# A change to a kernel

A Trainium2 kernel in Tile. Each change is traced through the code before it is run; then its result is given, and at the end why.

## The inputs

From the reference program:

~~~python
kernel_name = 'mk_prb_d2_jaxref_r8_3d2618'
~~~

The reference program's inputs, by name, type and shape:

~~~text
L0_attn_x: float32 [16, 512, 128]
L0_attn_wq_w: float32 [128, 128]
L0_attn_wk_w: float32 [128, 128]
L0_attn_wv_w: float32 [128, 128]
L0_attn_q_norm_w: float32 [128]
L0_attn_k_norm_w: float32 [128]
L0_attn_alpha_w: float32 [1, 8192]
L0_attn_theta_w: float32 [1, 8192]
L0_attn_eta_w: float32 [1, 8192]
L0_attn_mem_w0: float32 [256, 128]
L0_attn_mem_w1: float32 [128, 256]
L0_attn_mem_ln_w: float32 [128]
L0_ffn_conv_w: float32 [128, 128, 3]
L0_ffn_conv_b: float32 [128]
L0_ffn_wqkv: float32 [384, 128]
L0_ffn_bqkv: float32 [384]
L0_ffn_wo: float32 [128, 128]
L0_ffn_bo: float32 [128]
L0_ffn_ln1_g: float32 [128]
L0_ffn_ln1_b: float32 [128]
L0_ffn_gate_w: float32 [128, 8]
L0_ffn_gate_b: float32 [8]
L0_ffn_w1: float32 [8, 128, 512]
L0_ffn_b1: float32 [8, 512]
L0_ffn_w2: float32 [8, 512, 128]
L0_ffn_b2: float32 [8, 128]
L0_ffn_ln2_g: float32 [128]
L0_ffn_ln2_b: float32 [128]
L1_attn_Wqkv_w: float32 [384, 128]
L1_attn_Wqkv_b: float32 [384]
L1_attn_conv_w: float32 [128, 128, 3]
L1_attn_conv_b: float32 [128]
L1_attn_out_w: float32 [128, 128]
L1_attn_out_b: float32 [128]
L1_ffn_gate_weight: float32 [32, 128]
L1_ffn_gate_up_proj: float32 [32, 192, 128]
L1_ffn_down_proj: float32 [32, 128, 96]
~~~

## The kernel

This version passes the check below. Parts that the changes do not touch are left out, as marked.

~~~python
from contextlib import ExitStack
import numpy as np
import concourse.bass as bass
import concourse.tile as tile
from concourse import mybir
from concourse._compat import with_exitstack
F32 = mybir.dt.float32
I32 = mybir.dt.int32
FR = mybir.dt.float32r
BF = mybir.dt.bfloat16
AF = mybir.ActivationFunctionType
ALU = mybir.AluOpType
AX = mybir.AxisListType
P = 128
B, S, D = 16, 512, 128
N = B * S
TB = S // P
CHUNK = 64
NC = S // CHUNK
INTER = 256
HEADS, DH = 16, 8
NG = 4
# ... lines 23 to 25 left out
NTILE = N // P
BASE_LR = 0.01
SCALE = 1.0 / float(np.sqrt(DH))
BIG = 3.0e38
XW = D + EXP1
ROWSA = ["qn", "kn", "mln", "g1", "b1n", "bv0", "bo0"]
ROWSB = ["g2", "b2n", "bv1", "bo1"]
COLS = {"cb0": 0, "bq0": 1, "bk0": 2, "bq1": 3, "bk1": 4, "cb1": 5, "iota": 6, "fb": 7}
NCOLS = 7 + EXP0 * 4
CONST = {"ident": 128, "ones": 128}
CONST0 = {"selp": 128, "mjc": 64, "mc": 8, "w3": 192}
CONST1 = {"tri": 128, "caus": 128, "eoff": 32}
PA = {"wq": 128, "wk": 128, "wv": 128, "mem": 512, "w1T": 256}
PB = {"cw": 384, "wq": 128, "wk": 128, "wv": 128, "wo": 128}
PD = {"wq": 128, "wk": 128, "wv": 128, "cw": 384, "wo": 128, "gw": 32}
def offsets(table):
    out, at = {}, 0
    for name, width in table.items():
        out[name] = (at, at + width)
        at += width
    return out, at
class Pack:
    def __init__(self, t, table):
        self.t, (self.at, _) = t, offsets(table)
    def __call__(self, name):
        lo, hi = self.at[name]
        return self.t[:, lo:hi]
def bc(ap, axis, n):
    u = ap.unsqueeze(axis)
    shape = list(u.shape)
    shape[axis] = n
    return u.to_broadcast(shape)
@with_exitstack
def network(ctx: ExitStack, tc: tile.TileContext, a, out):
    nc = tc.nc
    PSUM = bass.MemoryType.PSUM
    const = ctx.enter_context(tc.tile_pool(name="const", bufs=1))
    dram = ctx.enter_context(tc.tile_pool(name="dram", bufs=1, space=bass.MemoryType.DRAM))
    sm = ctx.enter_context(tc.tile_pool(name="sm", bufs=4))
    acc = dram.tile([N + P, D], F32, name="acc")
    ao = dram.tile([B, P, TB, D], F32, name="ao")
    x1d = dram.tile([2, B, P, S], F32, name="x1d")
    xw = dram.tile([N, XW], F32, name="xw")
    xt = dram.tile([2, B, P, S], F32, name="xt")
    ctab = dram.tile([EXP1 * NTILE, P], F32, name="ctab")
    zrow = dram.tile([2, NH, S], F32, name="zrow")
    rowd = {n: [dram.tile([NT8, 2, 32, S], F32, name=f"{n}{i}") for i in range(3)] for n in ("rq", "rk", "r2")}
    tops = [dram.tile([16, S], F32, name=f"top{i}") for i in range(4)]
# ... lines 74 to 78 left out
    def load(pool, name, shape):
        t = pool.tile(shape, F32, bufs=1, name="sb_" + name)
        nc.sync.dma_start(t, a[name])
        return t
    def load_rows(pool, name, names):
        t = pool.tile([P, len(names) * D], F32, bufs=1, name="sb_" + name)
        nc.sync.dma_start(t, a[name].partition_broadcast(P))
        return {n: t[:, i * D : (i + 1) * D] for i, n in enumerate(names)}
    C = Pack(load(const, "const", [P, sum(CONST.values())]), CONST)
    ident, ones = C("ident"), C("ones")
    cols = load(const, "cols", [P, NCOLS])
    gw0 = load(const, "gw0", [P, EXP0])
    eb2 = load(const, "eb2", [EXP0, D])
    nhalf = const.tile([P, 8], F32, name="nhalf")
    nc.gpsimd.memset(nhalf, -0.5)
    phalf = const.tile([P, 1], F32, name="phalf")
    nc.gpsimd.memset(phalf, 0.5)
    totT = const.tile([EXP1, NTILE], F32, name="totT")
    row = load_rows(const, "rowsC", ["gb"])
    def col(name, i=0):
        k = COLS[name] + i
        return cols[:, k : k + 1]
    pools, done = {}, set()
    def after(*marks):
        while not all(m in done for m in marks):
            yield
    def work(name):
        return pools["ps"].tile([P, 512], F32, tag="work", bufs=pools["work"], name=name)
    def toks(ap):
        return ap.rearrange("p (t d) -> p t d", d=P)
    def flat(ap):
        return ap.rearrange("p t d -> p (t d)")
    def mm(o, lhsT, rhs, start=True, stop=True):
        nc.tensor.matmul(o, lhsT=lhsT, rhs=rhs, start=start, stop=stop)
    def rsqrt(dst, src, scale, eps, n):
        t = sm.tile([P, n], F32, tag="rs_t", name="rs_t")
        nc.gpsimd.tensor_scalar(t, src, scale, eps, ALU.mult, ALU.add)
        nc.gpsimd.tensor_tensor(dst, t, nhalf[:, :n], ALU.pow)
    def moments(src, out):
        st = sm.tile([P, TB, 6], F32, tag="ln_st", name="ln_st")
        mv = sm.tile([P, TB, 2], F32, tag="ln_mv", name="ln_mv")
        rs = sm.tile([P, TB], F32, tag="ln_rs", name="ln_rs")
        for t in range(TB):
            nc.vector.bn_stats(st[:, t, :], src[:, t, :])
            nc.vector.bn_aggr(mv[:, t, :], st[:, t, :])
            if t == 1:
                yield
        rsqrt(rs, mv[:, :, 1], 1.0, 1e-5, TB)
        out.append((mv, rs))
        yield
    def layernorm(dst, src, gain=None, shift=None):
        got = []
        yield from moments(src, got)
        mv, rs = got[0]
        for t in range(TB):
            nc.gpsimd.tensor_scalar(
                dst[:, t, :], src[:, t, :], mv[:, t, 0:1], rs[:, t : t + 1], ALU.subtract, ALU.mult
            )
            if t % 2 == 1:
                yield
        if gain is not None:
            nc.gpsimd.tensor_tensor(dst, dst, bc(gain, 1, TB), ALU.mult)
            yield
            nc.gpsimd.tensor_tensor(dst, dst, bc(shift, 1, TB), ALU.add)
            yield
    def turn4(src, name="tp"):
        tp = work(name)
        for t in range(4):
            nc.tensor.transpose(tp[:, t * P : (t + 1) * P], src(t), ident)
        return tp
    def transpose_tokens(dst, src):
        nc.scalar.copy(dst, turn4(lambda t: src[:, t, :]))
    def rms_rows(dst, y, n, pool):
        ss = sm.tile([P, n], F32, tag="ss", name="ss")
        for t in range(n):
            sq = pool.tile([P, D], F32, tag="junk", name="sq")
            nc.scalar.activation(sq, y[:, t, :], AF.Square, accum_out=ss[:, t : t + 1])
        rsqrt(dst, ss, 1.0 / D, 1e-6, n)
    def idle(n):
        for _ in range(n):
            yield
    class Turns:
        def __init__(self, stages):
            self.stages, self.live, self.turn = stages, [], 0
        def run(self, until=None):
            while (self.stages or self.live) and (until is None or not until()):
                self.live += [x[1:] for x in self.stages if x[0] <= self.turn]
                self.stages = [x for x in self.stages if x[0] > self.turn]
                self.live.sort(key=lambda x: x[0])
                self.live = [x for x in self.live if next(x[1], StopIteration) is not StopIteration]
                self.turn += 1
    def padded_values(pool, i):
        vp = pool.tile([P, TB, HEADS, 32], F32, bufs=1, name=f"vp{i}")
        nc.gpsimd.memset(vp, 0.0)
        for j in range(2):
            nc.gpsimd.memset(
                vp.rearrange("p t (b j) x -> p (t b) j x", j=2)[:, :, j, 16 * j + DH : 16 * j + DH + 1], 1.0
            )
        return vp
    def key_rows(pool, i):
        kx = pool.tile([P, NH, S], FR, bufs=1, name=f"kx{i}")
        nc.gpsimd.memset(kx.bitcast(F32), 1.0)
        return kx
    def split_rows(att, p, bias, order, dst):
        hi = att.tile([P, S], FR, tag="hi", bufs=1, name="hi")
        lo = att.tile([P, S], FR, tag="lo", bufs=1, name="lo")
        nc.scalar.activation(hi, p, AF.Identity, bias=bias)
        yield
        nc.vector.scalar_tensor_tensor(lo, p, bias, hi.bitcast(F32), ALU.add, ALU.subtract)
        at = dst.rearrange("t r (d j) s -> j (t r d) s", j=4)
        for j in range(4):
            nc.sync.dma_start(at[j], (hi, lo)[order[j]].bitcast(F32))
        yield
    def project_values(w, bias, src, vp):
        pv = work("pv")
        for t in range(TB):
            mm(pv[:, t * P : (t + 1) * P], src[:, t * P : (t + 1) * P], w)
        yield
        v = vp.rearrange("p t (b j) x -> p t b j x", j=2)
        src = pv.rearrange("p (t b j x) -> p t b j x", t=TB, j=2, x=DH)
        b8 = bias.rearrange("p (b j x) -> p b j x", j=2, x=DH)
        for j in range(2):
            nc.vector.tensor_tensor(
                v[:, :, :, j, 16 * j : 16 * j + DH], src[:, :, :, j, :], bc(b8[:, :, j, :], 1, TB), ALU.add
            )
        yield
    def widths(causal):
        for i in range(TB):
            n = S if not causal else S - i * P
            per = {S: 1, 3 * P: 1, 2 * P: 2, P: 4}[n]
            for t in range(0, NH, per):
                yield i, n, per, t
    def rows_in(pool, kx, c, src_q, src_k):
        q = pool.tile([P, NH, S], FR, tag="qx", bufs=pools["qx"], name="qx")
        for r in range(2):
            for dst, src in ((q, src_q), (kx, src_k)):
                nc.sync.dma_start(
                    dst[64 * r : 64 * r + 32, :, :].bitcast(F32),
                    src[NH * c : NH * c + NH, r].rearrange("t x s -> x t s"),
                )
            nc.sync.dma_start(q[64 * r + 32 : 64 * r + 34, :, :].bitcast(F32), zrow)
        return q
    ntop = [0]
    def largest(att, q, k, causal):
        nm = att.tile([P, TB, 2, NH], F32, tag="nm", name="nm")
        for i, n, per, t in widths(causal):
            qt = TB - 1 - i
            s = pools["ps"].tile([P, 2, 512], F32, tag="p1", bufs=pools["p1"], name="s1")
            sv = s[:, :, 0 : per * n].rearrange("p r (i n) -> p r i n", i=per)
            for u in range(per):
                for r in range(2):
                    rr = slice(64 * r, 64 * r + 34)
                    mm(sv[:, r, u, :], q[rr, t + u, qt * P : (qt + 1) * P], k[rr, t + u, :n])
            if causal:
                for r in range(2):
                    dg = sv[:, r, :, n - P : n]
                    nc.vector.tensor_tensor(dg, dg, bc(row["caus"], 1, per), ALU.add)
            nc.vector.tensor_reduce(nm[:, qt, :, t : t + per], sv, AX.X, ALU.max, negate=True)
            yield
        mp = att.tile([P, TB, 2, 2, NH], F32, tag="mp", name="mp")
        nc.vector.tensor_copy(mp[:, :, :, 0, :].bitcast(FR), nm)
        nc.vector.tensor_tensor(mp[:, :, :, 1, :].bitcast(FR), nm, mp[:, :, :, 0, :], ALU.subtract)
        yield
        tp = work("tpm")[0:16, :]
        for t in range(TB):
            nc.tensor.transpose(tp[:, t * P : (t + 1) * P], mp[:, t].rearrange("p r i x -> p (r i x)"), ident)
        m = att.tile([16, S], FR, tag="m", bufs=1, name="m")
        nc.scalar.copy(m, tp)
        at = tops[ntop[0] % 4]
        ntop[0] += 1
        nc.sync.dma_start(at, m.bitcast(F32))
        for r in range(2):
            nc.sync.dma_start(
                q[64 * r + 32 : 64 * r + 34, :, :].bitcast(F32),
                at[8 * r : 8 * r + 8, :].rearrange("(i t) s -> i t s", t=NH),
            )
        yield
    def weighted(att, q, k, vp, c, causal, cn):
        cnv = cn.rearrange("p t (a c j d) -> p (t a) c j d", c=2, j=2, d=DH)
        old, later = [], []
        pc = pools["ps"].tile([P, 512], F32, tag="ctx", bufs=1, name="pc")
        def values(heads):
            for kt, n, t, r, e in heads:
                g = 2 * (t % 2) + r
                j = t // 2
                mm(
                    pc[32 * g : 32 * g + 32, S - n :], vp[:, kt, 4 * g + 2 * c + j, :], e,
                    start=(kt == 0 and j == 0), stop=(kt == TB - 1 and j == 1),
                )
            if kt == TB - 1 and t == NH - 1:
                cs = att.tile([P, S], F32, tag="cs", bufs=1, name="cs")
                nc.scalar.copy(cs, pc)
                later.append(cs)
        def tail(n):
            for _ in range(n):
                if len(old) >= 4:
                    values([old.pop(0) for _ in range(4)])
        for kt, n, per, t in widths(causal):
            s = pools["ps"].tile([P, 2, 512], F32, tag="p2", bufs=pools["p2"], name="s2")
            sv = s[:, :, 0 : per * n].rearrange("p r (i n) -> p r i n", i=per)
            for u in range(per):
                for r in range(2):
                    rr = slice(64 * r, 64 * r + 34)
                    mm(sv[:, r, u, :], k[rr, t + u, kt * P : (kt + 1) * P], q[rr, t + u, S - n :])
            tail(2)
            e = att.tile([P, 2, 512], F32, tag="e", bufs=pools["e"], name="e")
            nc.scalar.activation(e[:, :, 0 : per * n], s[:, :, 0 : per * n], AF.Exp, scale=SCALE)
            ev = e[:, :, 0 : per * n].rearrange("p r (i n) -> p r i n", i=per)
            if causal:
                for r in range(2):
                    nc.gpsimd.affine_select(
                        out=ev[:, r, :, 0:P], in_=ev[:, r, :, 0:P], pattern=[[0, per], [1, P]],
                        compare_op=ALU.is_ge, fill=0.0, base=0, channel_multiplier=-1,
                    )
            for u in range(per):
                for r in range(2):
                    old.append((kt, n, t + u, r, ev[:, r, u, :]))
            yield
        while old:
            tail(1)
            yield
        cs = later[0]
        tp = turn4(lambda t: cs[:, t * P : (t + 1) * P], "tpc")
        yield
        tv = tp.rearrange("p (b j x) -> p b j x", j=2, x=16)
        rec = sm.tile([P, TB * NG, 2], F32, tag="rec", name="rec")
        nc.vector.reciprocal(rec, tv[:, :, :, DH])
        nc.vector.tensor_tensor(cnv[:, :, c], tv[:, :, :, 0:DH], bc(rec, 3, DH), ALU.mult)
        yield
    def conv(o, w, src):
        mm(o, w(1), src, stop=False)
        mm(o[:, 1:S], w(0), src[:, 0 : S - 1], start=False, stop=False)
        mm(o[:, 0 : S - 1], w(2), src[:, 1:S], start=False)
    def ffn(ff, b, slots):
        yield from after(("x1", b))
        ac = ff.tile([P, TB, D], F32, tag="x1", bufs=1, name="ac")
        nc.sync.dma_start(flat(ac), x1d[0, b])
        x1T = ff.tile([P, S], F32, tag="x1T", bufs=1, name="x1T")
        nc.sync.dma_start(x1T, x1d[1, b])
        w1, w2 = {}, {}
        def fetch1(e):
            w1[e] = ff.tile([P, DFF], F32, tag="ew1", bufs=2, name="ew1")
            nc.sync.dma_start(w1[e], a["ew1"][:, e, :])
        def fetch2(e):
            w2[e] = ff.tile([P, 4, D], F32, tag="ew2", bufs=2, name="ew2")
            nc.sync.dma_start(w2[e], a["ew2"][:, e])
# ... lines 325 to 327 left out
        pr = sm.tile([P, TB, EXP0], F32, tag="pr", bufs=2, name="pr")
        prT = ff.tile([EXP0, S], F32, tag="prT", bufs=1, name="prT")
        def gate():
# ... lines 331 to 334 left out
            mx = sm.tile([P, TB], F32, tag="mx", name="mx")
            nc.vector.tensor_tensor(pr, pgt, bc(row["gb"][:, 0:EXP0], 1, TB), ALU.add)
            nc.vector.tensor_reduce(mx, pr, AX.X, ALU.max)
            nc.vector.tensor_tensor(pr, pr, bc(mx, 2, EXP0), ALU.subtract)
            yield
            nc.scalar.activation(pr, pr, AF.Exp)
            yield
            sp = sm.tile([P, TB], F32, tag="sp", name="sp")
# ... lines 343 to 347 left out
            for t in range(TB):
                nc.tensor.transpose(ptp[0:EXP0, t * P : (t + 1) * P], pr[:, t, :], ident)
            nc.scalar.copy(prT, ptp[0:EXP0, :])
            yield from idle(2)
            pb2 = toks(work("pb2"))
            for t in range(TB):
                mm(pb2[:, t, :], prT[:, t * P : (t + 1) * P], eb2)
            y = ff.tile([P, TB, D], F32, tag="y", bufs=2, name="y")
            nc.scalar.copy(flat(y), flat(pb2))
            nc.gpsimd.tensor_tensor(ac, ac, y, ALU.add)
            yield
        hs, pye = {}, [None]
        def first(i):
            e, f = divmod(i, 4)
            if e + 1 < EXP0 and f < 2:
                (fetch1, fetch2)[f](e + 1)
            ph = work("phe")
            mm(ph, w1[e][:, f * P : (f + 1) * P], x1T)
            hs[i] = ff.tile([P, S], F32, tag="hTe", bufs=3, name="hTe")
            nc.scalar.activation(hs[i], ph, AF.Relu, bias=col("fb", i))
        def second(i):
# ... lines 369 to 372 left out
            for t in range(TB):
                nc.tensor.matmul(
                    pye[0][:, t, :], lhsT=h[:, t * P : (t + 1) * P], rhs=w2[e][:, f, :],
                    start=(f == 0 and t == 0), stop=(f == 3), skip_group_check=True,
                )
            if f == 3:
                y = ff.tile([P, TB, D], F32, tag="y", bufs=2, name="y")
# ... lines 380 to 384 left out
        for i in range(1, n):
            units += [(first, i), (second, i - 1)]
        units.append((second, n - 1))
        gating, at = gate(), 0
        for turn in range(slots):
            while at < len(units) and at * slots < (turn + 1) * len(units):
                units[at][0](units[at][1])
                at += 1
# ... lines 393 to 395 left out
        nc.sync.dma_start(x1d[0, b], flat(ac))
        done.add(("ffn", b))
        yield
    ORDERED = {mybir.EngineType.PE}
    NT = B // 2
    stage = ExitStack()
    st = stage.enter_context(tc.tile_pool(name="state", bufs=1))
    A = Pack(load(st, "pa", [P, sum(PA.values())]), PA)
    row.update(load_rows(st, "rowsA", ROWSA))
    for n in ("wq", "wk", "wv"):
        nc.scalar.mul(A(n), A(n), 0.5)
    th = st.tile([P, NT, NC], F32, name="th")
    gates = st.tile([P, 2, NC], F32, name="gates")
    beta = st.tile([P, NC], F32, name="beta")
# ... lines 410 to 414 left out
    surp = st.tile([P, 2 * INTER], F32, name="surp")
    nc.gpsimd.memset(surp, 0.0)
    sln = st.tile([P, D], F32, name="sln")
    nc.gpsimd.memset(sln, 0.0)
    def logistic(ap):
        nc.vector.tensor_scalar(ap, ap, 0.5, 0.5, ALU.mult, ALU.add)
    with tc.tile_pool(name="p0", bufs=3) as p0, tc.tile_pool(name="p01", bufs=1) as p01, \
            tc.tile_pool(name="ps0", bufs=2, space=PSUM) as ps0:
        pools.update(ps=ps0, work=4)
        zero = p01.tile([P, D], F32, name="zero")
        nc.gpsimd.memset(zero, 0.0)
# ... lines 426 to 428 left out
        xnT = p01.tile([P, N], F32, name="xnT")
        for b in range(B):
            xb = p0.tile([P, TB, D], F32, tag="xb", name="xb")
            nc.sync.dma_start(xb, x_b[b])
            xn = p0.tile([P, TB, D], F32, tag="xn", name="xn")
            got = []
            for _ in moments(xb, got):
                pass
            (mv, rs), = got
            for t in range(TB):
                nc.vector.tensor_scalar(
# ... lines 440 to 448 left out
        g3 = p01.tile([P, 3], F32, name="g3")
        nc.vector.tensor_copy(g3, pg[:, 0:3])
        gr = p01.tile([P, 80], F32, name="gr")
# ... lines 452 to 465 left out
    s1 = stage.enter_context(tc.tile_pool(name="scan", bufs=1))
    att = stage.enter_context(tc.tile_pool(name="attA", bufs=2))
    fa = stage.enter_context(tc.tile_pool(name="fa", bufs=2))
    ffa = stage.enter_context(tc.tile_pool(name="ffa", bufs=1))
    psA = stage.enter_context(tc.tile_pool(name="psA", bufs=2, space=PSUM))
    stage.enter_context(tc.manual_schedule(engines=ORDERED))
    pools.update(ps=psA, p1=1, p2=1, work=3, qx=3, e=3)
    Wt = Pack(load(fa, "pb", [P, sum(PB.values())]), PB)
    vps = [padded_values(fa, i) for i in range(2)]
    kxs = [key_rows(fa, i) for i in range(3)]
    def silu_half(dst, lhs, w):
        p = work("pj")
        for t in range(4):
            mm(p[:, t * D : (t + 1) * D], lhs(t), w)
        nc.scalar.activation(dst, p, AF.Tanh)
        yield
        nc.vector.scalar_tensor_tensor(dst, dst, 1.0, p, ALU.add, ALU.mult)
        yield
    def side(*parts):
        going, parts = [], list(parts)
        while parts or going:
            if parts:
                going.append(parts.pop(0))
            going = [g for g in going if next(g, StopIteration) is not StopIteration]
            yield
    def tokens_of(c):
        xc = s1.tile([P, B, CHUNK], F32, tag="gy", name="xc")
        nc.sync.dma_start(xc, xt[0].rearrange("b p (c t) -> c p b t", t=CHUNK)[c])
        return xc.rearrange("p b t -> p (b t)")
    def scan():
        xc = tokens_of(0)
        yield from idle(2)
        for c in range(NC):
            es = s1.tile([P, 2 * INTER + D], F32, tag="es", name="es")
            eb = s1.tile([P, 2 * INTER + D], F32, tag="eb", name="eb")
# ... lines 501 to 504 left out
            ln2 = sm.tile([P, D], F32, tag="ln2", bufs=2, name="ln2")
            nc.gpsimd.tensor_tensor(ln2, ln, ln, ALU.mult)
            k = s1.tile([P, NT, D], F32, tag="k", name="k")
            v = s1.tile([P, NT, D], F32, tag="v", name="v")
            def half(dst, w, q):
                return silu_half(
                    flat(dst[:, 4 * q : 4 * q + 4, :]),
                    lambda t: xc[:, (4 * q + t) * P : (4 * q + t + 1) * P], A(w),
                )
            yield from side(half(k, "wk", 0), half(k, "wk", 1), half(v, "wv", 0), half(v, "wv", 1))
            rk = sm.tile([P, NT], F32, tag="r_k", name="r_k")
# ... lines 516 to 521 left out
            kT = s1.tile([P, NT * P], F32, tag="kT", name="kT")
            for q in range(2):
                nc.scalar.copy(kT[:, q * S : (q + 1) * S], turn4(lambda t: k[:, 4 * q + t, :]))
                yield
            h = s1.tile([P, NT, INTER], F32, tag="h", name="h")
            ds = s1.tile([P, NT, INTER], F32, tag="ds", name="ds")
            def hidden(q):
# ... lines 529 to 532 left out
                sg = s1.tile([P, 2, INTER], F32, tag="sg", bufs=2, name="sg")
# ... lines 534 to 542 left out
            hT = s1.tile([P, 2, NT * P], F32, tag="hT", name="hT")
            for q in range(2):
                for i in range(2):
                    tp = turn4(lambda t: h[:, 4 * q + t, i * P : (i + 1) * P])
                    nc.scalar.copy(hT[:, i, q * S : (q + 1) * S], tp)
                    yield
            ry = sm.tile([P, NT], F32, tag="r_y", name="r_y")
            yh = s1.tile([P, NT, D], F32, tag="yh", name="yh")
            def read(q):
# ... lines 552 to 558 left out
                half = slice(4 * q, 4 * q + 4)
                nc.scalar.copy(yh[:, half, :], py)
                rms_rows(ry[:, half], yh[:, half, :], 4, s1)
                yield from idle(3)
# ... lines 563 to 565 left out
            gy = s1.tile([P, NT, D], F32, tag="gy", name="gy")
            nc.gpsimd.tensor_tensor(gy, yh, bc(ln, 1, NT), ALU.mult)
            nc.gpsimd.tensor_tensor(gy, gy, kv, ALU.add)
            g2 = s1.tile([P, 2, NT, D], F32, tag="hT", name="g2")
# ... lines 570 to 580 left out
            m = sm.tile([P, NT], F32, tag="m", name="m")
# ... lines 582 to 587 left out
            tr = sm.tile([P, NT], F32, tag="tr", name="tr")
# ... lines 589 to 594 left out
            dyT = s1.tile([P, NT * P], F32, tag="kT", name="dyT")
            for q in range(2):
                nc.scalar.copy(dyT[:, q * S : (q + 1) * S], turn4(lambda t: dy[:, 4 * q + t, :]))
                yield
            def back(q):
                pp = work("pdh").rearrange("p (t i) -> p t i", i=INTER)
                for t in range(2):
                    mm(pp[:, t, :], dyT[:, (2 * q + t) * P : (2 * q + t + 1) * P], w1)
                dq = ds[:, 2 * q : 2 * q + 2, :]
                yield
                nc.vector.tensor_tensor(dq, dq, pp, ALU.mult)
                yield
            yield from side(*[back(q) for q in range(4)])
            pgr = work("pgr")
            for q in range(4):
# ... lines 610 to 619 left out
            n2 = sm.tile([P, 2], F32, tag="n2", name="n2")
            junk = s1.tile([P, 2 * INTER], F32, tag="sg", bufs=2, name="junk")
            nc.scalar.activation(junk, pgr, AF.Square, accum_out=n2[:, 0:1])
            nc.scalar.activation(junk[:, 0:D], pln, AF.Square, accum_out=n2[:, 1:2])
            gsb = s1.tile([P, 2 * INTER + D], F32, tag="gsb", name="gsb")
            nc.scalar.copy(gsb[:, 0 : 2 * INTER], pgr)
            nc.scalar.copy(gsb[:, 2 * INTER :], pln)
            yield
            n1 = sm.tile([P, 1], F32, tag="n1", name="n1")
# ... lines 629 to 632 left out
            cl = sm.tile([P, 1], F32, tag="cl", name="cl")
            nc.scalar.copy(cl, pn)
            nc.gpsimd.tensor_tensor(cl, cl, phalf, ALU.pow)
            nc.gpsimd.tensor_scalar(cl, cl, 1e-6, None, ALU.add)
# ... lines 637 to 644 left out
            for i in range(2):
                nc.tensor.transpose(pw[:, i * P : (i + 1) * P], w1[:, i * P : (i + 1) * P], ident)
            nc.scalar.copy(w1T.rearrange("p i o -> p (i o)"), pw)
            yield
        live, b = [], 0
        while live or b < B:
            if b < B:
                live.append(readout(b))
                b += 1
            for _ in range(6):
                live = [g for g in live if next(g, StopIteration) is not StopIteration]
                yield
    def readout(b):
        xb = s1.tile([P, TB, D], F32, tag=("k", "v", "es")[b % 3], name="xb")
        nc.sync.dma_start(xb, x_b[b])
        xT = s1.tile([P, S], F32, tag=("hT", "kT")[b % 2], name="xTr")
        nc.sync.dma_start(xT, xt[0, b])
        yield from idle(2)
        q = s1.tile([P, TB, D], F32, tag=("yh", "eb", "gy")[b % 3], name="rq")
        yield from silu_half(flat(q), lambda t: xT[:, t * P : (t + 1) * P], A("wq"))
        rq = sm.tile([P, TB], F32, tag="r_q", name="r_q")
# ... lines 666 to 669 left out
        qT = s1.tile([P, S], F32, tag="sg", bufs=2, name="qT")
        transpose_tokens(qT, q)
        yield from idle(1)
        hT = s1.tile([P, 2, S], F32, tag=("h", "ds")[b % 2], name="hTq")
        def hidden(i):
            pp = work("ppq")
            mm(pp, w0T[:, i * P : (i + 1) * P], qT)
            nc.scalar.activation(hT[:, i, :], pp, AF.Tanh, scale=0.5)
            nc.scalar.activation(hT[:, i, :], hT[:, i, :], AF.Copy, scale=0.5, bias=0.5)
            yield
            nc.vector.tensor_tensor(hT[:, i, :], hT[:, i, :], pp, ALU.mult)
            yield
        yield from side(hidden(0), hidden(1))
        py = toks(work("pyq"))
# ... lines 684 to 686 left out
        ry = sm.tile([P, TB], F32, tag="r_yq", name="r_yq")
        y = s1.tile([P, TB, D], F32, tag="gsb", name="yq")
        nc.scalar.copy(y, py)
        rms_rows(ry, y, TB, s1)
        yield from idle(3)
# ... lines 692 to 697 left out
    live = {}
    def front0(b):
        z = live[b] = {"vp": vps[b % 2]}
        xT = fa.tile([P, S], F32, tag="st", bufs=2, name="xT")
        nc.sync.dma_start(xT, xt[0, b])
# ... lines 703 to 705 left out
        xcT = z["xcT"] = fa.tile([P, S], F32, tag="xcT", bufs=3, name="xcT")
# ... lines 707 to 713 left out
        yield from idle(6)
        yield from project_values(Wt("wv"), row["bv0"], xcT, z["vp"])
    def tops0(b, c):
        z = live[b]
        z["k", c] = kxs[(2 * b + c) % 3]
        z["q", c] = rows_in(att, z["k", c], c, z["rq"], z["rk"])
        yield from idle(3)
        yield from largest(att, z["q", c], z["k", c], False)
    def back0(b, c):
        z = live[b]
        if c == 0:
            z["cn"] = att.tile([P, TB, D], F32, tag="cn", name="cn")
        yield from weighted(att, z["q", c], z["k", c], z["vp"], c, False, z["cn"])
    def post0(b):
        z = live.pop(b)
        xcT, cn = z["xcT"], z["cn"]
        cT = fa.tile([P, S], F32, tag="st", bufs=2, name="cT")
        transpose_tokens(cT, cn)
        yield from idle(2)
        po = toks(work("po"))
        for t in range(TB):
            tk = slice(t * P, (t + 1) * P)
            mm(po[:, t, :], cT[:, tk], Wt("wo"), stop=False)
            mm(po[:, t, :], xcT[:, tk], ident, start=False)
        x1 = fa.tile([P, TB, D], F32, tag="x1", bufs=1, name="x1")
        yield
        nc.vector.tensor_tensor(x1, po, bc(row["bo0"], 1, TB), ALU.add)
        yield
        yield from layernorm(x1, x1, row["g1"], row["b1n"])
        nc.sync.dma_start(x1d[0, b], flat(x1))
        yield from idle(4)
        x1T = fa.tile([P, S], F32, tag="st", bufs=2, name="x1T")
        transpose_tokens(x1T, x1)
        nc.sync.dma_start(x1d[1, b], x1T)
        done.add(("x1", b))
        yield
    TA, FA, EARLY = 32, 73, 6
    def early():
        for b in range(EARLY):
            yield from ffn(ffa, b, FA)
    Turns(
        [(0, 3, scan()), (75, 2, early())]
        + [(b * TA, 4, front0(b)) for b in range(B)]
        + [(b * TA + 10 + 16 * c, 0, tops0(b, c)) for b in range(B) for c in range(2)]
        + [(b * TA + 37 + 16 * c, 1, back0(b, c)) for b in range(B) for c in range(2)]
        + [(b * TA + 75, 4, post0(b)) for b in range(B)]
    ).run()
    stage.close()
    stage = ExitStack()
    l1 = stage.enter_context(tc.tile_pool(name="l1", bufs=2))
    mw = stage.enter_context(tc.tile_pool(name="mow", bufs=1))
    psB = stage.enter_context(tc.tile_pool(name="psB", bufs=2, space=PSUM))
    stage.enter_context(tc.manual_schedule(engines=ORDERED))
    att = l1
    pools.update(ps=psB, p1=1, p2=1, work=3, qx=4, e=4)
    D1 = Pack(load(l1, "pd", [P, sum(PD.values())]), PD)
    C1 = Pack(load(l1, "const1", [P, sum(CONST1.values())]), CONST1)
    row.update(load_rows(l1, "rowsB", ROWSB), caus=C1("caus"), tri=C1("tri"))
    vps = [padded_values(l1, i) for i in range(3)]
    kxs = [key_rows(l1, i) for i in range(4)]
    experts = ExitStack()
    ff = experts.enter_context(tc.tile_pool(name="ff", bufs=2))
    def middle(b):
        yield from after(("ffn", b))
        ac = ff.tile([P, TB, D], F32, tag="am", name="am")
        nc.sync.dma_start(flat(ac), x1d[0, b])
        xa = ff.tile([P, TB, D], F32, tag="st", bufs=4, name="xa")
        nc.sync.dma_start(xa, acc_b[b])
        x2 = ff.tile([P, TB, D], F32, tag="st", bufs=4, name="x2")
        yield from idle(2)
        yield from layernorm(x2, ac, row["g2"], row["b2n"])
        nc.gpsimd.tensor_tensor(x2, x2, xa, ALU.add)
        nc.sync.dma_start(acc_b[b], x2)
        yield from idle(3)
        xwt = ff.tile([P, TB, XW], F32, tag="xwt", bufs=1, name="xwt")
        xn2 = xwt[:, :, 0:D]
        yield from layernorm(xn2, x2)
        yield from idle(3)
        xT = ff.tile([P, S], F32, tag="st", bufs=4, name="xT2")
        transpose_tokens(xT, xn2)
        nc.sync.dma_start(xt[1, b], xT)
        done.add(("x2", b))
        yield from idle(2)
        prl = work("prl")[:, 0 : TB * EXP1].rearrange("p (t e) -> p t e", e=EXP1)
# ... lines 798 to 800 left out
        lg = sm.tile([P, TB, EXP1], F32, tag="lg", name="lg")
        nc.vector.tensor_copy(lg, prl)
        t8 = sm.tile([P, TB, TOPK], F32, tag="t8", name="t8")
        lr = sm.tile([P, TB, EXP1], F32, tag="lr", name="lr")
        for t in range(TB):
            nc.vector.max(t8[:, t, :], lg[:, t, :])
            nc.vector.match_replace(lr[:, t, :], t8[:, t, :], lg[:, t, :], -BIG)
            if t == 1:
# ... lines 809 to 811 left out
        nc.vector.tensor_tensor(lg, lg, bc(t8[:, :, 0], 2, EXP1), ALU.subtract)
        yield
        nc.scalar.activation(lg, lg, AF.Exp)
        pct = work("pct")[0:EXP1, :]
        for t in range(TB):
            mm(pct[:, t * P : (t + 1) * P], lr[:, t, :], row["tri"])
        ct = ff.tile([EXP1, TB, P], F32, tag="st", bufs=4, name="ct")
        nc.scalar.copy(ct.rearrange("e t n -> e (t n)"), pct)
        nc.sync.dma_start(ctab_v[:, b * TB : (b + 1) * TB, :], ct)
        yield
        nc.vector.tensor_tensor(lg, lg, lr, ALU.mult)
        sw = sm.tile([P, TB], F32, tag="sw", name="sw")
        nc.vector.tensor_reduce(sw, lg, AX.X, ALU.add)
        nc.vector.reciprocal(sw, sw)
        nc.vector.tensor_tensor(xwt[:, :, D:], lg, bc(sw, 2, EXP1), ALU.mult)
        nc.vector.tensor_copy(totT[:, b * TB : (b + 1) * TB], ct[:, :, P - 1])
        nc.sync.dma_start(xw_b[b], xwt)
        done.add(("xw", b))
        yield
    live = {}
    def front1(b):
        z = live[b] = {"vp": vps[b % 3]}
        xT = l1.tile([P, S], F32, tag="st", bufs=2, name="xT")
        nc.sync.dma_start(xT, xt[1, b])
        yield from idle(2)
        for n, order in (("q", (0, 0, 1, 1)), ("k", (0, 1, 0, 1))):
            pj = work("pj" + n)
            mm(pj, D1("w" + n), xT)
            z["r" + n] = rowd["r" + n][b % 3]
            yield from split_rows(l1, pj, col(f"b{n}1"), order, z["r" + n])
        yield from project_values(D1("wv"), row["bv1"], xT, z["vp"])
    nth = [0]
    def tops1(b, i, c):
        z = live[b]
        z["k", c] = kxs[nth[0] % 4]
        nth[0] += 1
        z["q", c] = rows_in(l1, z["k", c], c, z["rq" if i == 0 else "r2"], z["rk"])
        yield from idle(2)
        yield from largest(l1, z["q", c], z["k", c], True)
    def back1(b, i, c):
        z = live[b]
        if c == 0:
            z["cn"] = l1.tile([P, TB, D], F32, tag="cn", name="cn")
        yield from weighted(l1, z["q", c], z["k", c], z["vp"], c, True, z["cn"])
    def between(b):
        z = live[b]
        cT = l1.tile([P, S], F32, tag="st", bufs=2, name="cT")
        transpose_tokens(cT, z["cn"])
        yield from idle(2)
        pq = work("pq2")
        conv(pq, lambda j: D1("cw")[:, j * P : (j + 1) * P], cT)
        z["r2"] = rowd["r2"][b % 3]
        yield from split_rows(l1, pq, col("cb1"), (0, 0, 1, 1), z["r2"])
    def last(b):
        z = live.pop(b)
        cT = l1.tile([P, S], F32, tag="st", bufs=2, name="cT")
        transpose_tokens(cT, z["cn"])
        yield from idle(2)
        po = toks(work("po1"))
        for t in range(TB):
            mm(po[:, t, :], cT[:, t * P : (t + 1) * P], D1("wo"))
        yield
        xo = l1.tile([P, TB, D], F32, tag="st", bufs=2, name="xo")
        nc.vector.tensor_tensor(xo, po, bc(row["bo1"], 1, TB), ALU.add)
        nc.sync.dma_start(ao[b], xo)
        yield
    istar = mw.tile([P, EXP1], F32, name="istar")
    base = mw.tile([P, EXP1], F32, name="base")
    rowi = mw.tile([P, EXP1], I32, name="rowi")
    tok = mw.tile([P, EXP1], F32, name="tok")
    def moe(mo):
        memE = load(mo, "mske", [EXP1, EXP1])
        cur = totT
        s_ = 1
        while s_ < NTILE:
            nxt = mo.tile([EXP1, NTILE], F32, tag=f"cum{s_}", bufs=1, name=f"cum{s_}")
            nc.vector.tensor_copy(nxt[:, 0:s_], cur[:, 0:s_])
            nc.vector.tensor_tensor(nxt[:, s_:], cur[:, s_:], cur[:, : NTILE - s_], ALU.add)
            cur, s_ = nxt, 2 * s_
        per = 512 // NTILE
        for u in range(EXP1 // per):
            es = slice(u * per, (u + 1) * per)
            bd = mo.tile([EXP1, per, NTILE], F32, tag="bd", name="bd")
            nc.vector.tensor_tensor(bd, bc(cur, 1, per), bc(memE[:, es], 2, NTILE), ALU.mult)
            pt = work("pt")
            mm(pt, ones[0:EXP1, :], bd.rearrange("k e i -> k (e i)"))
            ptv = pt.rearrange("p (e i) -> p e i", i=NTILE)
            le = mo.tile([P, per, NTILE], F32, tag="le", name="le")
            nc.vector.tensor_scalar(le, ptv, col("iota"), None, ALU.is_le)
            nc.vector.tensor_reduce(istar[:, es], le, AX.X, ALU.add)
            nc.vector.tensor_tensor(le, le, ptv, ALU.mult)
            nc.vector.tensor_reduce(base[:, es], le, AX.X, ALU.max)
            yield
        nc.vector.tensor_scalar(base, base, -1.0, col("iota"), ALU.mult, ALU.add)
        rowf = mo.tile([P, EXP1], F32, tag="rowf", bufs=1, name="rowf")
# ... lines 907 to 909 left out
        def count(e):
            lt = mo.tile([P, P], F32, tag="lt", name="lt")
            nc.vector.tensor_scalar(
                lt, gts[e], base[:, e : e + 1], None, ALU.is_le, ALU.add, accum_out=tok[:, e : e + 1]
            )
        for e in range(EXP1):
            gt = mo.tile([P, P], F32, tag="gt", bufs=12, name="gt")
# ... lines 917 to 920 left out
            )
            gts.append(gt)
            if e >= 8:
                count(e - 8)
# ... lines 925 to 930 left out
        gidf = mo.tile([P, EXP1], F32, tag="gidf", bufs=1, name="gidf")
        nc.vector.tensor_scalar(gidf, tok, float(N - 1), None, ALU.min)
        gidx = mo.tile([P, EXP1], I32, tag="gidx", bufs=1, name="gidx")
        nc.vector.tensor_copy(gidx, gidf)
        inv = mo.tile([P, EXP1], F32, tag="inv", bufs=1, name="inv")
        nc.vector.tensor_scalar(inv, tok, float(N), col("iota"), ALU.is_ge, ALU.mult)
        nc.vector.scalar_tensor_tensor(inv, tok, float(N), inv, ALU.min, ALU.add)
        sidx = mo.tile([P, EXP1], I32, tag="sidx", bufs=1, name="sidx")
        nc.vector.tensor_copy(sidx, inv)
        yield
        def fetch(e2):
            es = slice(2 * e2, 2 * e2 + 2)
            gu = mo.tile([P, 2, 2 * FF1], F32, tag="gu", bufs=3, name="gu")
            nc.sync.dma_start(gu, a["gu"][:, es, :])
            dn = mo.tile([FF1, 2, D], F32, tag="dn", bufs=3, name="dn")
            nc.sync.dma_start(dn, a["dn"][:, es, :])
            xg = mo.tile([P, 2, XW], F32, tag="xg", bufs=3, name="xg")
# ... lines 948 to 955 left out
        def pair(e2, gu, dn, xg):
# ... lines 957 to 959 left out
            xgT = mo.tile([P, 2, P], F32, tag="xgT", name="xgT")
            nc.scalar.copy(xgT.rearrange("p i c -> p (i c)"), tp)
            yield
            pgu = work("pgu")[0:FF1, :].rearrange("p (u i c) -> p u i c", u=2, i=2)
# ... lines 964 to 966 left out
            pgs = mo.tile([FF1, 2, 2, P], F32, tag="pgs", name="pgs")
            he = mo.tile([FF1, 2, P], F32, tag="he", name="he")
            nc.scalar.activation(he, pgu[:, 0], AF.Tanh, scale=0.5)
            nc.scalar.copy(pgs, pgu)
            yield
            nc.vector.tensor_scalar(he, he, 0.5, 0.5, ALU.mult, ALU.add)
# ... lines 973 to 976 left out
            eo = mo.tile([P, 2, D], F32, tag="eo", name="eo")
# ... lines 978 to 984 left out
            for i in range(2):
                e = 2 * e2 + i
                nc.gpsimd.indirect_dma_start(
                    out=acc, out_offset=bass.IndirectOffsetOnAxis(ap=sidx[:, e : e + 1], axis=0),
                    in_=eo[:, i, :], in_offset=None,
                    bounds_check=N + P - 1, oob_is_err=True, compute_op=ALU.add,
                )
            yield
        ahead = [fetch(0), fetch(1)]
        yield from idle(2)
        going = []
        for e2 in range(EXP1 // 2):
            going.append(pair(e2, *ahead.pop(0)))
            if e2 + 2 < EXP1 // 2:
                ahead.append(fetch(e2 + 2))
            for _ in range(3):
                going = [g for g in going if next(g, StopIteration) is not StopIteration]
                yield
        while going:
            going = [g for g in going if next(g, StopIteration) is not StopIteration]
            yield
    def total(mo, b):
        x1 = mo.tile([P, TB, D], F32, tag="fin", bufs=4, name="fin")
        nc.sync.dma_start(x1, acc_b[b])
        x2 = mo.tile([P, TB, D], F32, tag="fin", bufs=4, name="fin2")
        nc.sync.dma_start(x2, ao[b])
        yield
        nc.gpsimd.tensor_tensor(x1, x1, x2, ALU.add)
        nc.sync.dma_start(out_b[b], x1)
        yield
    TBB, FB, L1 = 44, 62, 20
    def late():
        for b in range(EARLY, B):
            yield from ffn(ff, b, FB)
    turns = Turns(
        [(0, 2, late())]
        + [(b * TBB, 4, middle(b)) for b in range(B)]
        + [(b * TBB + L1, 4, front1(b)) for b in range(B)]
        + [(b * TBB + L1 + 10 + 66 * i + 11 * c, 0, tops1(b, i, c)) for b in range(B) for i in range(2) for c in range(2)]
        + [(b * TBB + L1 + 31 + 66 * i + 11 * c, 1, back1(b, i, c)) for b in range(B) for i in range(2) for c in range(2)]
        + [(b * TBB + L1 + 59, 4, between(b)) for b in range(B)]
        + [(b * TBB + L1 + 125, 4, last(b)) for b in range(B)]
    )
    turns.run(until=lambda: ("xw", B - 1) in done)
    experts.close()
    with tc.tile_pool(name="mo", bufs=2) as mo:
        end = turns.turn + 90
        turns.stages.append((turns.turn, 3, moe(mo)))
        turns.stages += [(max(end + b, b * TBB + L1 + 131), 5, total(mo, b)) for b in range(B)]
        turns.run()
    stage.close()
def head_of(t, r):
    return 4 * (2 * (t % 2) + r) + 2 * (t // 4) + (t % 4) // 2
ORDER = [DH * head_of(t, r) + d for t in range(NT8) for r in range(2) for d in range(DH)]
def layouts(i):
    f = lambda n: np.asarray(i[n])
    g0 = lambda n: f("L0_attn_" + n)
    f0 = lambda n: f("L0_ffn_" + n)
    a1 = lambda n: f("L1_attn_" + n)
    r = {"x": g0("x")}
    p = np.arange(P)
    caus = np.where(p[None, :] > p[:, None], -1e30, 0.0)
    jc = np.arange(64)
    const = {
        "ident": np.eye(P),
        "ones": np.ones((P, P)),
        "tri": p[:, None] <= p[None, :],
        "selp": (p[:, None] // NC) % 2 == p[None, :] // CHUNK,
        "caus": caus,
        "mjc": (p[:, None] // NC // 2 == jc[None, :] // NC) & (p[:, None] % NC == jc[None, :] % NC),
        "mc": p[:, None] % NC == np.arange(NC)[None, :],
        "eoff": np.broadcast_to(np.arange(EXP1) * NTILE, (P, EXP1)),
# ... lines 1057 to 1059 left out
    gb[:EXP0] = f0("gate_b")
    rows = {
        "qn": g0("q_norm_w"), "kn": g0("k_norm_w"), "mln": g0("mem_ln_w"),
        "g1": f0("ln1_g"), "b1n": f0("ln1_b"), "g2": f0("ln2_g"), "b2n": f0("ln2_b"),
        "bv0": f0("bqkv")[2 * D :], "bo0": f0("bo"),
        "bv1": a1("Wqkv_b")[2 * D :], "bo1": a1("out_b"), "gb": gb,
    }
    r["rowsA"] = np.concatenate([rows[n] for n in ROWSA])
    r["rowsC"] = gb
    r["rowsB"] = np.concatenate([rows[n] for n in ROWSB])
    cols = [
        f0("conv_b")[:, None],
# ... lines 1072 to 1110 left out
def kernel(**inputs):
# ... lines 1112 to 1115 left out
    for name, v in layouts(inputs).items():
        arrays[f"in_{name}"] = v
        args[name] = nc.dram_tensor(
            f"in_{name}", v.shape, mybir.dt.from_np(v.dtype), kind="ExternalInput"
        ).ap()
    out = nc.dram_tensor("out_0", (B, S, D), F32, kind="ExternalOutput").ap()
# ... lines 1122 to 1126 left out
~~~

## The check

Each version is built for the chip and then run in the instruction-level simulator with its race detector on. The run must end, and the outputs must be finite and agree with the reference within bounds. A version can fail by a data race, a semaphore race, a deadlock, NaN or inf, wrong values, a read of memory that it has not written, or a refusal by the build. The simulator fills memory that was never written with NaN and refuses most reads of bytes that still belong to an earlier tile. Tile gives a tile its slot at its first write; tiles of one tag take their slots in the order in which the code first writes them, while other ready work may be reordered; a deadlock over slots is found when the kernel is built.

## Change 1, to the kernel above

~~~diff
--- before.py
+++ after.py
@@ -166,7 +166,7 @@
                 self.stages = [x for x in self.stages if x[0] > self.turn]
                 self.live.sort(key=lambda x: x[0])
                 self.live = [x for x in self.live if next(x[1], StopIteration) is not StopIteration]
-                self.turn += 1
+                self.turn += 1; global TURNS_; TURNS_ = self.turn
     def padded_values(pool, i):
         vp = pool.tile([P, TB, HEADS, 32], F32, bufs=1, name=f"vp{i}")
         nc.gpsimd.memset(vp, 0.0)
@@ -758,6 +758,7 @@
         + [(b * TA + 37 + 16 * c, 1, back0(b, c)) for b in range(B) for c in range(2)]
         + [(b * TA + 75, 4, post0(b)) for b in range(B)]
     ).run()
+    print("TURNS", TURNS_)
     stage.close()
     stage = ExitStack()
     l1 = stage.enter_context(tc.tile_pool(name="l1", bufs=2))
@@ -830,6 +831,7 @@
         yield
     live = {}
     def front1(b):
+        yield from after(("x2", b))
         z = live[b] = {"vp": vps[b % 3]}
         xT = l1.tile([P, S], F32, tag="st", bufs=2, name="xT")
         nc.sync.dma_start(xT, xt[1, b])
@@ -839,21 +841,31 @@
             mm(pj, D1("w" + n), xT)
             z["r" + n] = rowd["r" + n][b % 3]
             yield from split_rows(l1, pj, col(f"b{n}1"), order, z["r" + n])
+        done.add(("rows", b, 0))
+        yield from after(*[("back", b - 3, 1, 1)] * (b > 2))
         yield from project_values(D1("wv"), row["bv1"], xT, z["vp"])
+        done.add(("vals", b))
     nth = [0]
     def tops1(b, i, c):
+        yield from after(("rows", b, i))
+        n, nth[0] = nth[0], nth[0] + 1
+        yield from after(*[("used", n - 4)] * (n > 3))
         z = live[b]
-        z["k", c] = kxs[nth[0] % 4]
-        nth[0] += 1
+        z["k", c] = kxs[n % 4]
         z["q", c] = rows_in(l1, z["k", c], c, z["rq" if i == 0 else "r2"], z["rk"])
         yield from idle(2)
         yield from largest(l1, z["q", c], z["k", c], True)
+        z["n", i, c] = n
+        done.add(("tops", b, i, c))
     def back1(b, i, c):
+        yield from after(("tops", b, i, c), ("vals", b), *[("back", b, i, 0)] * c)
         z = live[b]
         if c == 0:
             z["cn"] = l1.tile([P, TB, D], F32, tag="cn", name="cn")
         yield from weighted(l1, z["q", c], z["k", c], z["vp"], c, True, z["cn"])
+        done.update((("back", b, i, c), ("used", z["n", i, c])))
     def between(b):
+        yield from after(("back", b, 0, 1))
         z = live[b]
         cT = l1.tile([P, S], F32, tag="st", bufs=2, name="cT")
         transpose_tokens(cT, z["cn"])
@@ -862,7 +874,9 @@
         conv(pq, lambda j: D1("cw")[:, j * P : (j + 1) * P], cT)
         z["r2"] = rowd["r2"][b % 3]
         yield from split_rows(l1, pq, col("cb1"), (0, 0, 1, 1), z["r2"])
+        done.add(("rows", b, 1))
     def last(b):
+        yield from after(("back", b, 1, 1))
         z = live.pop(b)
         cT = l1.tile([P, S], F32, tag="st", bufs=2, name="cT")
         transpose_tokens(cT, z["cn"])
@@ -874,6 +888,7 @@
         xo = l1.tile([P, TB, D], F32, tag="st", bufs=2, name="xo")
         nc.vector.tensor_tensor(xo, po, bc(row["bo1"], 1, TB), ALU.add)
         nc.sync.dma_start(ao[b], xo)
+        done.add(("ao", b))
         yield
     istar = mw.tile([P, EXP1], F32, name="istar")
     base = mw.tile([P, EXP1], F32, name="base")
@@ -1003,7 +1018,9 @@
         while going:
             going = [g for g in going if next(g, StopIteration) is not StopIteration]
             yield
+        done.add(("moe",))
     def total(mo, b):
+        yield from after(("moe",), ("ao", b))
         x1 = mo.tile([P, TB, D], F32, tag="fin", bufs=4, name="fin")
         nc.sync.dma_start(x1, acc_b[b])
         x2 = mo.tile([P, TB, D], F32, tag="fin", bufs=4, name="fin2")
@@ -1028,10 +1045,10 @@
     turns.run(until=lambda: ("xw", B - 1) in done)
     experts.close()
     with tc.tile_pool(name="mo", bufs=2) as mo:
-        end = turns.turn + 90
         turns.stages.append((turns.turn, 3, moe(mo)))
-        turns.stages += [(max(end + b, b * TBB + L1 + 131), 5, total(mo, b)) for b in range(B)]
+        turns.stages += [(turns.turn, 5, total(mo, b)) for b in range(B)]
         turns.run()
+    print("TURNS", TURNS_)
     stage.close()
 def head_of(t, r):
     return 4 * (2 * (t % 2) + r) + 2 * (t // 4) + (t % 4) // 2
~~~

### Trace

1. The diff, hunk by hunk.
   - `Turns.run`: adds `global TURNS_` after the increment. Python only.
   - Two `print("TURNS", TURNS_)` lines. No instruction.
   - `front1`: waits for `("x2", b)`, sets `rows` and `vals`, and waits for `("back", b - 3, 1, 1)` before writing `vps[b % 3]`.
   - `tops1`: waits for `rows`, takes its number `n` first, then waits for `("used", n - 4)`. Touches `kxs[n % 4]`, tags `qx` and `p1`.
   - `back1`: waits for `tops`, `vals`, and for c=1 also `("back", b, i, 0)`. Touches PSUM tags `p2`, `ctx`, `work` and SBUF tags `e`, `cs`.
   - `between`, `last`: wait for the matching `back`. Tag `st`.
   - `moe`, `total`: marks replace the constants `end` and `L1 + 131`. Touches `acc`, `ao`, tag `fin`.

2. Is the `global` form legal? `TURNS_` is not used in `run` before the declaration, and a `global` statement may follow a semicolon. `network` never assigns the name, so the print reads the module global, which the loop has set by then. Both prints are harmless.

3. Lengths in turns are needed. `NH`: `tops` has 16 rows and `mp` flattens to 2·2·NH, so NH = 4. Causal `widths` gives 4 units at n=512, 4 at 384, 2 at 256 and 1 at 128, which is 11. Let F = 44b + 20 be the start turn of `front1(b)`.

4. Does `("x2", b)` delay `front1`? `middle` with `ffn` done: idle 2, layernorm with gain 6, idle 3, layernorm 4, idle 3, which is 18 yields. The mark comes at 44b+18, before 44b+20. The late `ffn` of b=6+k sets its mark at turn 66(k+1) - 1, while `middle` of that b starts at 44(6+k). For k=0 that is 65 against 264, for k=9 659 against 660. The printed yields show no delay; part of `ffn` and `middle` is left out.

5. `front1`: idle 2, two `split_rows` of 2 yields each, so `rows` at F+6. `vals` comes at F+8 if the `back` of b-3 is done. `tops1(b,0,0)` starts at F+10, so `rows` causes no delay.

6. `tops1`: idle 2, 11 units, one yield after `mp`, one at the end: 15. So `tops(b,0,0)` is marked at F+25, `tops(b,0,1)` (start F+21) at F+36. Both precede their `back1` at F+31 and F+42.

7. `back1`: 11 unit yields. Length of `old` after each unit: 2, 4, 2, 4, 2, 4, 2, 4, then 4, 4, 8. The `while old` loop pops 4 twice, 2 yields. Then one after `turn4` and one at the end: 15 yields, mark at start+15. Values matmuls into `pc` run from relative turn 2 (unit 2 finds four heads) to relative turn 12, where `cs` is copied.

8. The start spacing between c=0 and c=1 is `11 * c`. In the passing code c=1 begins at relative turn 11 and makes its first write of its own `pc` at relative turn 13, one turn after the last write of the earlier `pc` at 12. That is exactly what `tag="ctx", bufs=1` needs.

9. The new line `*[("back", b, i, 0)] * c` asks for the mark at relative turn 15, not 11. `back1(b,0,0)` runs F+31 to F+46. Both have priority 1 and the sort is stable, so c=1 resumes in turn F+46 itself, four turns later than before. It now has units at F+46..F+56 and values from F+48 to F+58.

10. Does the next `back1` in the sequence also move? It is `back1(b-1,1,0)`, scheduled at (F-44)+31+66 = F+53. Its waits are `tops(b-1,1,0)`, `vals(b-1)`, and nothing for c=0. Its `tops1` starts at F-44+86 = F+42 by arithmetic: 10+66=76, so F+32, not F+42. Its rows come from `between(b-1)`.

11. Correcting the start in step 10: `tops1(b-1,1,0)` starts at F+32 and is marked at F+47. `between(b-1)` now waits for back(b-1,0,1), relative turn 61 of b-1, adds 4 yields and marks `rows(b-1,1)` at 65, before 76. Its number waits for a `used` four back, that is (b-2,1,0), ended at relative 24 of b-1's clock, long over. So nothing holds `back1(b-1,1,0)`, and it starts at F+53.

12. Now with numbers, b=1, F=64. `back1(1,0,1)` has its units at turns 110..120 and writes its `pc` in turns 112..122. `back1(0,1,0)` starts at 117, has units at 117, 118, 119, and in turn 119 `tail(2)` finds four heads and calls `values`, the first write of its own `pc`. In turns 120, 121 and 122 `back1(1,0,1)` still issues matmuls into the earlier `pc`, and `nc.scalar.copy(cs, pc)` follows only in 122.

13. Is there a second slot? `pools["ps"].tile([P, 512], F32, tag="ctx", bufs=1, name="pc")` has one. The first write at turn 119 must wait until the earlier `pc` is released, which needs its matmuls of turns 120 to 122 and the `cs` copy. Could those be moved ahead? `tc.manual_schedule(engines=ORDERED)` with `ORDERED = {mybir.EngineType.PE}` keeps TensorE in code order, so they stand behind the waiting matmul. That is a cycle.

14. The first batch, b=0, shows no such overlap: (0,0,0) 51..66, (0,0,1) 66..81, (1,0,0) 95..110. The cycle first arises at turn 119.

15. Remaining waits. `used`: (b+1,0,0) at F+54 needs (b,0,0), done F+46; (b+1,0,1) at F+65 needs F+61. Both close in time. `vals(b)` needs (b-3,1,1): relative 112 to 127 of its own clock, that is F-5, before F+6. The Python generators therefore all end; the marks themselves form no endless loop.

16. `total` waits for `("moe",)` and `("ao", b)`, both set after the writing DMAs are issued, and Tile tracks `acc` and `ao` reads. No fault there.

17. Weighing: the marks are logically consistent, but serialising c=1 behind the whole of c=0 shifts it over the start of the next `back1`. Two accumulations then alternate on the one `ctx` slot with TensorE order fixed. The forecast is a slot deadlock, found while the kernel is built.

Verdict before the run: it deadlocks (chance of passing: 6 in 100).

### Result

The version deadlocked.

~~~text
DeadlockException: Deadlock detected!
Tile x1T_17092 (needed by I-17093, InstDMACopy from kernel.py::317) is waiting for a slot of tag 'x1T' (without tag= or offset=, a tile's tag is its name) of pool 'ff' (bufs=1); all of that tag's slots are held by x1T_15481.
Tile ac_17090 (needed by I-17091, InstDMACopy from kernel.py::315) is waiting for a slot of tag 'x1' of pool 'ff' (bufs=1); all of that tag's slots are held by ac_15479.
Tile qx_17012 (needed by I-17013, InstDMACopy from kernel.py::215) is waiting for a slot of tag 'qx' (without tag= or offset=, a tile's tag is its name) of pool 'l1' (bufs=4); all of that tag's slots are held by qx_15877, qx_16064, qx_16365, qx_16676.
Tile ew1_17094 (needed by I-17095, InstDMACopy from kernel.py::321) is waiting for a slot of tag 'ew1' (without tag= or offset=, a tile's tag is its name) of pool 'ff' (bufs=2); all of that tag's slots are held by ew1_16321, ew1_16547.
Tile ew2_17096 (needed by I-17097, InstDMACopy from kernel.py::324) is waiting for a slot of tag 'ew2' (without tag= or offset=, a tile's tag is its name) of pool 'ff' (bufs=2); all of that tag's slots are held by ew2_16378, ew2_16610.
Tile pc_16656 (needed by I-16735, InstMatmult from kernel.py::112) is waiting for a slot of tag 'ctx' of pool 'psB' (bufs=1); all of that tag's slots are held by pc_16454.
Tile am_21042 (needed by I-21043, InstDMACopy from kernel.py::780) is waiting for a slot of tag 'am' (without tag= or offset=, a tile's tag is its name) of pool 'ff' (bufs=2); all of that tag's slots are held by am_18430, am_19746.
If the tiles on a line above must be live at the same time, raise bufs= for their tag or give some of them another tag.
  line 1139, in kernel: with tile.TileContext(nc) as tc:
~~~

## Trying a fix

Steps 9, 12 and 13 found it: `pc_16656` waits at I-16735 for the only `ctx` slot, held by `pc_16454`; the other waits likely follow. The `("back", b, i, 0)` line is at fault; a repair needs an earlier mark, chained over all `back1`, keeping the 11-turn spacing.

~~~diff
--- before.py
+++ after.py
@@ -254,5 +254,5 @@
             )
         yield
-    def weighted(att, q, k, vp, c, causal, cn):
+    def weighted(att, q, k, vp, c, causal, cn, mark=None):
         cnv = cn.rearrange("p t (a c j d) -> p (t a) c j d", c=2, j=2, d=DH)
         old, later = [], []
@@ -295,4 +295,5 @@
                     old.append((kt, n, t + u, r, ev[:, r, u, :]))
             yield
+        done.add(mark)
         while old:
             tail(1)
@@ -858,10 +859,13 @@
         z["n", i, c] = n
         done.add(("tops", b, i, c))
+    seq = []
     def back1(b, i, c):
-        yield from after(("tops", b, i, c), ("vals", b), *[("back", b, i, 0)] * c)
+        yield from after(("tops", b, i, c), ("vals", b), *[("sums", b, i, 0)] * c)
+        prev, seq[:] = seq[:], [("sums", b, i, c)]
+        yield from after(*prev)
         z = live[b]
         if c == 0:
             z["cn"] = l1.tile([P, TB, D], F32, tag="cn", name="cn")
-        yield from weighted(l1, z["q", c], z["k", c], z["vp"], c, True, z["cn"])
+        yield from weighted(l1, z["q", c], z["k", c], z["vp"], c, True, z["cn"], ("sums", b, i, c))
         done.update((("back", b, i, c), ("used", z["n", i, c])))
     def between(b):
~~~

The mark falls at relative turn 11. The old `pc` gets its last matmuls at turns 11 and 12; the successor first writes at 13 or later, whatever its batch. Four starts of 11 turns fit `TBB` = 44, so no backlog is expected. A hidden risk is `total`: all 16 wake together on four `fin` slots, but their adds and stores can be reordered past waiting loads. Left-out yields weigh less. Chance of passing: 85 in 100.

The patched version passed the check.

The pass confirms that the slots can now be given in code order; the patched version was not run on a chip. It cures the fault and gives up only c=1's wait for the whole of c=0. "chained over all `back1`" is not proven necessary: the earlier mark alone restores the spacing. "all 16 wake together" guesses at left-out `moe` lines; `ao` of b=15 comes only at turn 808. `back0` still relies on fixed offsets.

## Why change 1 failed

The rule comes from the section on the check and from the code: a tile takes its slot at its first write, and `manual_schedule(engines=ORDERED)` keeps TensorE in code order. So on a one-slot tag whose tiles TensorE writes first, as with `ctx`, every TensorE instruction that the release of one tile needs must precede the first write of the next in the code. A last read on an engine outside `ORDERED`, such as `nc.scalar.copy(cs, pc)`, may stand later in the code, since ready work there can be reordered. Before the change, fixed starts 11 turns apart gave that order.

On a chip. The build stops while the instructions are being ordered, so no program exists and nothing reaches a chip.

The trace in hindsight. The trace's forecast was right and so was its cause. Steps 9, 12 and 13 decided it, and the patched version passes with the spacing restored.

Step 10 is false in "starts at F-44+86 = F+42": 20 is already in F, so the start is F - 44 + 76 = F+32, which the same step notes and step 11 adopts. Step 11 is false in "ended at relative 24 of b-1's clock": `back1(b-2,1,0)` ends at relative 68 of that clock, F+24, still before F+32, so its conclusion holds.

Step 4 rested partly on left-out lines of `ffn`; the lines of `middle` up to its `x2` mark are all printed. The trace named no second fault, and the passing run showed none.

To carry over. When a wait mark replaces or adds to fixed turn offsets among generators that share a one-slot PSUM tag under a fixed TensorE order, recompute the first and last write turn of every neighbouring user. Include the users from other batches whose start turn did not move.
